# Sweep A score buffers in PSUM: from two to three in rotation, with the transpose of the running maxima rehoused

A Trainium2 kernel in raw Bass, reviewed for correctness before it was run.

## The reference

~~~python
import numpy as np
import jax
import jax.numpy as jnp
def _softmax(x, axis=-1):
    return jax.nn.softmax(x, axis=axis)
def _gelu(x):
    return jax.nn.gelu(x, approximate=True)
def _silu(x):
    return jax.nn.silu(x)
def _sigmoid(x):
    return jax.nn.sigmoid(x)
def _layernorm(x, axis=-1, eps=1e-05):
    m = jnp.mean(x, axis=axis, keepdims=True)
    v = jnp.var(x, axis=axis, keepdims=True)
    return (x - m) / jnp.sqrt(v + eps)
def _scatter_add(tgt, idx, src, axis=0):
    return tgt.at[idx].add(src)
def _segment_sum(src, seg, n):
    return jax.ops.segment_sum(src, seg, n)
kernel_name = 'mk_perceiver_d1_seqx_r4_6f04aa'
def setup_inputs(seed: int=0):
    np.random.seed(seed)
    _w = jnp.asarray
    def _rec_inputs():
        import jax
        import jax.numpy as jnp
        _rk = jax.random.key(seed)
        x = 7.22e-05 + 1 * jax.random.normal(jax.random.fold_in(_rk, 1), (1, 128, 1024), jnp.float32)
        _lenS = 128 - jax.random.randint(jax.random.fold_in(_rk, 7), (1,), 0, max(1, 128 // 4) + 1, jnp.int32)
        _lenS2 = 12544 - jax.random.randint(jax.random.fold_in(_rk, 8), (1,), 0, max(1, 12544 // 4) + 1, jnp.int32)
        _ctx_4096P = jax.random.normal(jax.random.fold_in(_rk, 11), (1, 16, 1024), jnp.float32)
        _ctx_4096c = jax.random.dirichlet(jax.random.fold_in(_rk, 511), 0.3 * jnp.ones((16,), jnp.float32), (1, 12544))
        _ctx_4096t = jnp.einsum('bsk,bkd->bsd', _ctx_4096c, _ctx_4096P)
        _ctx_4096t = _ctx_4096t * jax.lax.rsqrt(jnp.mean(jnp.square(_ctx_4096t)) + 1e-12) * 0.953939
        ctx_4096 = 4.13588e-05 + 0.999923 * (_ctx_4096t + 0.3 * jax.random.normal(jax.random.fold_in(_rk, 611), (1, 12544, 1024), jnp.float32))
        return (x, ctx_4096)
    x, ctx_4096 = _rec_inputs()
    def _L0_xattn_setup():
        import jax, jax.numpy as jnp
        import numpy as np
        DIM = 1024
        NUM_HEADS = 32
        NUM_KV_HEADS = 8
        HEAD_DIM = DIM // NUM_HEADS
        KV_DIM = DIM // (NUM_HEADS // NUM_KV_HEADS)
        B, S = (1, 512)
        key = jax.random.key(seed)
        ks = jax.random.split(key, 7)
        w_scale = DIM ** (-0.5)
        return {'query': jax.random.normal(ks[0], (B, S, DIM), jnp.float32), 'key': jax.random.normal(ks[1], (B, S, DIM), jnp.float32), 'value': jax.random.normal(ks[2], (B, S, DIM), jnp.float32), 'Wq': jax.random.normal(ks[3], (DIM, DIM), jnp.float32) * w_scale, 'Wk': jax.random.normal(ks[4], (DIM, KV_DIM), jnp.float32) * w_scale, 'Wv': jax.random.normal(ks[5], (DIM, KV_DIM), jnp.float32) * w_scale, 'Wo': jax.random.normal(ks[6], (DIM, DIM), jnp.float32) * w_scale}
    _L0_xattn_all = _L0_xattn_setup()
    _L0_xattn_in = {k: v for k, v in _L0_xattn_all.items() if k in ('Wq', 'Wk', 'Wv', 'Wo')}
    del _L0_xattn_all
    def _L0_attn_setup():
        import jax, jax.numpy as jnp
        import numpy as np
        N_STATE = 64
        SEQ_L = 1024
        BATCH, HCH = (16, 128)
        DT_MIN, DT_MAX = (0.001, 0.1)
        def _make_DPLR_HiPPO(N):
            P = np.sqrt(1 + 2 * np.arange(N))
            A = P[:, None] * P[None, :]
            A = np.tril(A) - np.diag(np.arange(N))
            nhippo = -A
            p = 0.5 * np.sqrt(2 * np.arange(1, N + 1) + 1.0)
            q = 2 * p
            S = nhippo + p[:, None] * q[None, :]
            Lambda, V = np.linalg.eig(S)
            Vc = V.conj().T
            p_t = Vc @ p
            q_t = Vc @ q.conj()
            return (Lambda, p_t, q_t, Vc)
        def _ri(z):
            return np.stack([z.real, z.imag], axis=-1).astype(np.float32)
        def _cplx(x_ri):
            return x_ri[..., 0] + 1j * x_ri[..., 1]
        def _s4_kernel(Lambda, p, q, B, Ct, step, L):
            Omega = jnp.exp(-2j * jnp.pi * (jnp.arange(L) / L))
            g = 2.0 / step * ((1.0 - Omega) / (1.0 + Omega))
            c = 2.0 / (1.0 + Omega)
            denom = g[:, None] - Lambda[None, :]
            cauchy = lambda v: (v[None, :] / denom).sum(-1)
            k00 = cauchy(Ct.conj() * B)
            k01 = cauchy(Ct.conj() * p)
            k10 = cauchy(q.conj() * B)
            k11 = cauchy(q.conj() * p)
            at_roots = c * (k00 - k01 * (1.0 / (1.0 + k11)) * k10)
            return jnp.fft.ifft(at_roots, L).real
        key = jax.random.key(seed)
        k_u, k_ct, k_b, k_d, k_ls = jax.random.split(key, 5)
        Lambda, p, q, Vc = _make_DPLR_HiPPO(N_STATE)
        u = jax.random.normal(k_u, (BATCH, HCH, SEQ_L), dtype=jnp.float32)
        Ct_ri = jax.random.normal(k_ct, (1, N_STATE, 2), dtype=jnp.float32) / np.sqrt(N_STATE)
        Bp = jax.random.normal(k_b, (N_STATE, 1), dtype=jnp.float32) / np.sqrt(N_STATE)
        D = jax.random.uniform(k_d, (1,), dtype=jnp.float32)
        log_step = jax.random.uniform(k_ls, (1,), dtype=jnp.float32, minval=np.log(DT_MIN), maxval=np.log(DT_MAX))
        return {'u': u, 'Lambda_ri': jnp.asarray(_ri(Lambda)), 'p_ri': jnp.asarray(_ri(p)), 'q_ri': jnp.asarray(_ri(q)), 'Vc_ri': jnp.asarray(_ri(Vc)), 'Ct_ri': Ct_ri, 'Bp': Bp, 'D': D, 'log_step': log_step}
    _L0_attn_all = _L0_attn_setup()
    _L0_attn_in = {k: v for k, v in _L0_attn_all.items() if k in ('Lambda_ri', 'p_ri', 'q_ri', 'Vc_ri', 'Ct_ri', 'Bp', 'D', 'log_step')}
    del _L0_attn_all
    def _L0_ffn_setup():
        import jax, jax.numpy as jnp
        import numpy as np
        BITS = 8
        EPS = 1e-08
        D_IN = 1024
        D_OUT = 1024
        def _quantize_maxabs(x, scale, bits, eps):
            qmax = 2 ** (bits - 1) - 1
            step = jnp.maximum(scale, eps) / qmax
            return jnp.clip(jnp.round(x / step), -qmax, qmax) * step
        key = jax.random.key(seed)
        k1, k2, k3 = jax.random.split(key, 3)
        hidden_states = jax.random.normal(k1, (4, 512, D_IN), dtype=jnp.float32)
        qmax = 2 ** (BITS - 1) - 1
        w = jax.random.normal(k2, (D_IN, D_OUT), dtype=jnp.float32) * 0.02
        w_scale = jnp.max(jnp.abs(w)) / qmax
        weight_quantized = jnp.clip(jnp.round(w / w_scale), -qmax, qmax) * w_scale
        bias = jax.random.normal(k3, (D_OUT,), dtype=jnp.float32) * 0.01
        x_scale = jnp.asarray(3.0, dtype=jnp.float32)
        return {'hidden_states': hidden_states, 'weight_quantized': weight_quantized, 'x_scale': x_scale, 'bias': bias}
    _L0_ffn_all = _L0_ffn_setup()
    _L0_ffn_in = {k: v for k, v in _L0_ffn_all.items() if k in ('weight_quantized', 'x_scale', 'bias')}
    del _L0_ffn_all
    return {'x': x, 'ctx_4096': ctx_4096, 'L0_xattn_Wq': _L0_xattn_in['Wq'], 'L0_xattn_Wk': _L0_xattn_in['Wk'], 'L0_xattn_Wv': _L0_xattn_in['Wv'], 'L0_xattn_Wo': _L0_xattn_in['Wo'], 'L0_attn_Lambda_ri': _L0_attn_in['Lambda_ri'], 'L0_attn_p_ri': _L0_attn_in['p_ri'], 'L0_attn_q_ri': _L0_attn_in['q_ri'], 'L0_attn_Vc_ri': _L0_attn_in['Vc_ri'], 'L0_attn_Ct_ri': _L0_attn_in['Ct_ri'], 'L0_attn_Bp': _L0_attn_in['Bp'], 'L0_attn_D': _L0_attn_in['D'], 'L0_attn_log_step': _L0_attn_in['log_step'], 'L0_ffn_weight_quantized': _L0_ffn_in['weight_quantized'], 'L0_ffn_x_scale': _L0_ffn_in['x_scale'], 'L0_ffn_bias': _L0_ffn_in['bias']}
def reference(x, ctx_4096, L0_xattn_Wq, L0_xattn_Wk, L0_xattn_Wv, L0_xattn_Wo, L0_attn_Lambda_ri, L0_attn_p_ri, L0_attn_q_ri, L0_attn_Vc_ri, L0_attn_Ct_ri, L0_attn_Bp, L0_attn_D, L0_attn_log_step, L0_ffn_weight_quantized, L0_ffn_x_scale, L0_ffn_bias):
    import jax
    import jax.numpy as jnp
    def _L0_xattn_ref(query, key, value, Wq, Wk, Wv, Wo):
        import jax, jax.numpy as jnp
        import numpy as np
        DIM = 1024
        NUM_HEADS = 32
        NUM_KV_HEADS = 8
        HEAD_DIM = DIM // NUM_HEADS
        KV_DIM = DIM // (NUM_HEADS // NUM_KV_HEADS)
        B, S = (1, 512)
        b, sq, _ = query.shape
        _, sk, _ = key.shape
        rep = NUM_HEADS // NUM_KV_HEADS
        q = (query @ Wq).reshape(b, sq, NUM_HEADS, HEAD_DIM).transpose(0, 2, 1, 3)
        k = (key @ Wk).reshape(b, sk, NUM_KV_HEADS, HEAD_DIM).transpose(0, 2, 1, 3)
        v = (value @ Wv).reshape(b, sk, NUM_KV_HEADS, HEAD_DIM).transpose(0, 2, 1, 3)
        k = jnp.repeat(k, rep, axis=1)
        v = jnp.repeat(v, rep, axis=1)
        scale = HEAD_DIM ** (-0.5)
        scores = jnp.einsum('bhqd,bhkd->bhqk', q, k) * scale
        probs = jax.nn.softmax(scores, axis=-1)
        out = jnp.einsum('bhqk,bhkd->bhqd', probs, v)
        out = out.transpose(0, 2, 1, 3).reshape(b, sq, DIM)
        return out @ Wo
    def _L0_attn_ref(u, Lambda_ri, p_ri, q_ri, Vc_ri, Ct_ri, Bp, D, log_step):
        import jax, jax.numpy as jnp
        import numpy as np
        N_STATE = 64
        SEQ_L = 1024
        BATCH, HCH = (16, 128)
        DT_MIN, DT_MAX = (0.001, 0.1)
        def _make_DPLR_HiPPO(N):
            P = np.sqrt(1 + 2 * np.arange(N))
            A = P[:, None] * P[None, :]
            A = np.tril(A) - np.diag(np.arange(N))
            nhippo = -A
            p = 0.5 * np.sqrt(2 * np.arange(1, N + 1) + 1.0)
            q = 2 * p
            S = nhippo + p[:, None] * q[None, :]
            Lambda, V = np.linalg.eig(S)
            Vc = V.conj().T
            p_t = Vc @ p
            q_t = Vc @ q.conj()
            return (Lambda, p_t, q_t, Vc)
        def _ri(z):
            return np.stack([z.real, z.imag], axis=-1).astype(np.float32)
        def _cplx(x_ri):
            return x_ri[..., 0] + 1j * x_ri[..., 1]
        def _s4_kernel(Lambda, p, q, B, Ct, step, L):
            Omega = jnp.exp(-2j * jnp.pi * (jnp.arange(L) / L))
            g = 2.0 / step * ((1.0 - Omega) / (1.0 + Omega))
            c = 2.0 / (1.0 + Omega)
            denom = g[:, None] - Lambda[None, :]
            cauchy = lambda v: (v[None, :] / denom).sum(-1)
            k00 = cauchy(Ct.conj() * B)
            k01 = cauchy(Ct.conj() * p)
            k10 = cauchy(q.conj() * B)
            k11 = cauchy(q.conj() * p)
            at_roots = c * (k00 - k01 * (1.0 / (1.0 + k11)) * k10)
            return jnp.fft.ifft(at_roots, L).real
        L = u.shape[-1]
        Lambda = _cplx(Lambda_ri)
        p = _cplx(p_ri)
        q = _cplx(q_ri)
        Vc = _cplx(Vc_ri)
        Ct = _cplx(Ct_ri).reshape(-1)
        B = (Vc @ Bp.astype(Vc.dtype)).reshape(-1)
        step = jnp.exp(log_step)[0]
        K = _s4_kernel(Lambda, p, q, B, Ct, step, L).astype(u.dtype)
        n = 2 * L
        y = jnp.fft.irfft(jnp.fft.rfft(u, n=n) * jnp.fft.rfft(K, n=n), n=n)[..., :L]
        return y + D[0] * u
    def _L0_ffn_ref(hidden_states, weight_quantized, x_scale, bias):
        import jax, jax.numpy as jnp
        import numpy as np
        BITS = 8
        EPS = 1e-08
        D_IN = 1024
        D_OUT = 1024
        def _quantize_maxabs(x, scale, bits, eps):
            qmax = 2 ** (bits - 1) - 1
            step = jnp.maximum(scale, eps) / qmax
            return jnp.clip(jnp.round(x / step), -qmax, qmax) * step
        orig_shape = hidden_states.shape[:-1]
        d = hidden_states.shape[-1]
        x_flat = hidden_states.reshape(-1, d)
        x_q = _quantize_maxabs(x_flat, x_scale, BITS, EPS).astype(weight_quantized.dtype)
        out = x_q @ weight_quantized
        out = out + bias.astype(out.dtype)[None, :]
        out = out.astype(hidden_states.dtype)
        return out.reshape(*orig_shape, weight_quantized.shape[1])
    x = x + _L0_xattn_ref(_layernorm(x, axis=-1), ctx_4096, ctx_4096, L0_xattn_Wq, L0_xattn_Wk, L0_xattn_Wv, L0_xattn_Wo)
    x = x + _L0_attn_ref(_layernorm(x, axis=-1), L0_attn_Lambda_ri, L0_attn_p_ri, L0_attn_q_ri, L0_attn_Vc_ri, L0_attn_Ct_ri, L0_attn_Bp, L0_attn_D, L0_attn_log_step)
    x = x + _L0_ffn_ref(_layernorm(x, axis=-1), L0_ffn_weight_quantized, L0_ffn_x_scale, L0_ffn_bias)
    return x
_drawn_inputs = setup_inputs
def setup_inputs(seed=0):
    import zlib
    import numpy as np
    out = dict(_drawn_inputs(seed))
    spreads = {}
    factors = {'L0_attn_Lambda_ri': 8.0,
     'L0_attn_p_ri': 8.0,
     'L0_attn_q_ri': 8.0,
     'L0_attn_Vc_ri': 8.0,
     'L0_attn_Ct_ri': 8.0,
     'L0_attn_Bp': 8.0,
     'L0_ffn_bias': 8.0}
    for name, (base, spread) in spreads.items():
        noise = np.random.default_rng([zlib.crc32(name.encode()), seed]).standard_normal(out[name].shape)
        drawn = base * np.exp(spread * noise) if base else spread * noise
        out[name] = jnp.asarray(drawn.astype(out[name].dtype))
    for name, factor in factors.items():
        out[name] = (out[name] * factor).astype(out[name].dtype)
    return out
~~~

## The kernel before

This version passed the check below.

Parts that the change does not touch are left out, as marked.

~~~python
from contextlib import ExitStack
import numpy as np
import concourse.bass as bass
from concourse import mybir
F32 = mybir.dt.float32
F32R = mybir.dt.float32r
ALU = mybir.AluOpType
ACT = mybir.ActivationFunctionType
AX = mybir.AxisListType
P = 128
DIM = 1024
CH = DIM // P
HEADS, KV_HEADS, HD = 32, 8, 32
REP = HEADS // KV_HEADS
KV = KV_HEADS * HD
SK = 12544
BLK = 256
TPB = BLK // P
NB = SK // BLK
UA = 2
UB = 2
PEELED = 12
STATES = 64
QMAX = 127.0
ROUND = 1.5 * 2.0 ** 23
SCALE = HD ** -0.5
QUADRANTS = 4
SQ = P // QUADRANTS
QD = DIM // QUADRANTS
ROWS_B = 3 * HD + 2
assert NB * BLK == SK and (NB - PEELED - 1) % UA == 0 and (NB - 1) % UB == 0 and PEELED % UA == 0
SLOTS = TPB * KV_HEADS
BANKS = [[2, 0, 4, 3, 1, 2, 0, 4, 3, 1, 2, 0, 4, 3, 1, 2], [0, 4, 3, 1, 2, 0, 4, 3, 1, 2, 4, 3, 0, 1, 4, 3]]
AHEAD = 5
DVE_RUNS = [[(0, 2), (2, 2), (4, 2), (8, 2), (10, 2), (12, 2)],
            [(0, 2), (2, 3), (5, 3), (8, 2), (10, 3), (13, 3)]]
NR = len(DVE_RUNS[0])
PE_SLOTS = [6, 7, 14, 15]
def run_of(slot, odd):
    return max(k for k, (first, _) in enumerate(DVE_RUNS[odd]) if first <= slot)
def since_last_use(slot, odd):
    both = BANKS[1 - odd] + BANKS[odd]
    at = SLOTS + slot
    return next(d for d in range(1, at + 1) if both[at - d] == both[at])
def build(nc, x, ctxt, wq, wk, wv, wo, lam, p_ri, q_ri, vc, ct, bp, dskip, log_step, wf, x_scale, bias,
          trig_lines, trig_parts, out):
    kt_dram = nc.dram_tensor("kt_dram", (NB, 2, 2, P, BLK), F32, kind="Internal").ap()
    v_dram = nc.dram_tensor("v_dram", (NB, P, TPB * KV), F32, kind="Internal").ap()
    kpad = nc.dram_tensor("kpad", (P + DIM,), F32, kind="Internal")
    with ExitStack() as top:
        def on(stack, name, shape, dt=F32):
            return stack.enter_context(nc.sbuf_tensor(name, shape, dt))
        def bank(stack, name, cols):
            return stack.enter_context(nc.psum_tensor(name, [P, cols], F32))
        def sem(name):
            return top.enter_context(nc.semaphore(name))
        xs = on(top, "xs", [P, DIM])
        hn = on(top, "hn", [P, DIM])
        qstack = on(top, "qstack", [P, HEADS * P], F32R)
        ident = on(top, "ident", [P, P])
        ones = on(top, "ones", [P, HD])
        mrun = on(top, "mrun", [P, HEADS])
        mneg = on(top, "mneg", [HEADS, 2, P], F32R)
        stats = on(top, "stats", [P, 2, 6])
        mv = on(top, "mv", [P, 2])
# ... lines 66 to 84 left out
        warm = on(top, "warm", [1, 1])
        with ExitStack() as early:
            wqs = on(early, "wqs", [P, CH, DIM // 2])
            hT = on(early, "hT", [P, CH, P])
            s4w = on(early, "s4w", [STATES, 2, DIM])
            s4m = on(early, "s4m", [STATES, 2, DIM])
            vcs = on(early, "vcs", [STATES, STATES, 2])
            bps = on(early, "bps", [STATES, STATES])
            vcb = on(early, "vcb", [STATES, STATES, 2])
        kst = [on(top, f"kst{i}", [P, KV_HEADS, BLK], F32R) for i in range(UB)]
        vst = [on(top, f"vst{i}", [P, TPB, KV]) for i in range(UB)]
        gt = on(top, "gt", [P, DIM])
        xb = on(top, "xb", [P, DIM])
        biasb = on(top, "biasb", [P, DIM])
        attn = on(top, "attn", [P, 2, REP, P])
        lrec = on(top, "lrec", [P, DIM])
        aT = on(top, "aT", [P, CH, P])
        with ExitStack() as sa:
            wkv_hi = on(sa, "wkv_hi", [P, CH, 2 * KV], F32R)
            wkv_lo = on(sa, "wkv_lo", [P, CH, 2 * KV], F32R)
            with ExitStack() as weights:
                wkv = on(weights, "wkv", [P, CH, 2 * KV])
            with ExitStack() as s4:
                lines = on(s4, "lines", [STATES, 3, DIM])
            on(sa, "place_of_wkv", [P, CH, 2 * KV])
            cin = [on(sa, f"cin{i}", [P, BLK // SQ, QD]) for i in range(2)]
            cT = on(sa, "cT", [P, CH, BLK])
            k_hi = [on(sa, f"k_hi{i}", [P, 2, BLK], F32R) for i in range(2)]
            k_lo = [on(sa, f"k_lo{i}", [P, 2, BLK], F32R) for i in range(2)]
            v_out = [on(sa, f"v_out{i}", [P, TPB * KV]) for i in range(2)]
            qbd = on(sa, "qbd", [P, 2, 4, REP * P], F32R)
            mxb = [on(sa, f"mxb{i}", [P, HEADS]) for i in range(2)]
            c_hi = [on(sa, f"c_hi{i}", [P, CH, BLK], F32R) for i in range(2)]
            c_lo = [on(sa, f"c_lo{i}", [P, CH, BLK], F32R) for i in range(2)]
            mps = bank(sa, "mps", 512)
            bank(sa, "unused", 512)
            kps = bank(sa, "kps", 512)
            vps = bank(sa, "vps", 512)
            sps = [bank(sa, f"sps{i}", 1024) for i in range(2)]
        with ExitStack() as sb:
            with ExitStack() as exponentials:
                prob = on(exponentials, "prob", [P, SLOTS * 512])
            wf_hi = on(sb, "wf_hi", [P, CH, DIM], F32R)
            lacc = on(sb, "lacc", [P, KV_HEADS * 512])
            wos = on(sb, "wos", [P, 2, REP, DIM])
            wf_lo = on(sb, "wf_lo", [P, CH, DIM], F32R)
            lpart = on(sb, "lpart", [P, 512])
            nT = on(sb, "nT", [P, CH, P], F32R)
            po = bank(sb, "po", 1024)
            sc = bank(sb, "sc", 5 * 512)
            lps = bank(sb, "lps", 512)
        d_wq_left, d_wq_right = sem("d_wq_left"), sem("d_wq_right")
        d_x, d_small, d_lines = sem("d_x"), sem("d_small"), sem("d_lines")
        d_wkv = [sem(f"d_wkv{i}") for i in range(4)]
        d_ctx = [sem(f"d_ctx{i}") for i in range(2)]
        d_ko = [sem(f"d_ko{i}") for i in range(2)]
        d_vo = [sem(f"d_vo{i}") for i in range(2)]
        d_k = [sem(f"d_k{i}") for i in range(UB)]
        d_v = [sem(f"d_v{i}") for i in range(UB)]
        d_q, d_trig = sem("d_q"), sem("d_trig")
        d_m, d_z, d_kp, d_g, d_out = sem("d_m"), sem("d_z"), sem("d_kp"), sem("d_g"), sem("d_out")
        d_wo, d_wf, d_fin = sem("d_wo"), sem("d_wf"), sem("d_fin")
        identity, consts = sem("identity"), sem("consts")
# ... lines 148 to 156 left out
        v_filled, v_done = sem("v_filled"), sem("v_done")
        s_filled, s_maxed, run_maxed = sem("s_filled"), sem("s_maxed"), sem("run_maxed")
        mT_filled, m_hi_done, m_done = sem("mT_filled"), sem("m_hi_done"), sem("m_done")
        step_exp, b_ready, s4_w, cau_filled, cau_copied, s4_b, ker_filled, ker_done = (
            sem("step_exp"), sem("b_ready"), sem("s4_w"), sem("cau_filled"), sem("cau_copied"), sem("s4_b"),
# ... lines 162 to 172 left out
        def load_ctx(eng, b, par):
            src = ctxt[0].rearrange("(b p g) (i d) -> b i p g d", p=SQ, g=BLK // SQ, i=QUADRANTS)[b]
            for i in range(QUADRANTS):
                eng.dma_start(cin[par][SQ * i:SQ * i + SQ, :, :], src[i]).then_inc(d_ctx[par], 16)
        def c_half(t, half):
            return t[:, 4 * half:4 * half + 4, :].rearrange("p c t -> p (c t)")
        def weight_part(t, s):
            return t[:, 4 * (s % 2):4 * (s % 2) + 4, KV * (s // 2):KV * (s // 2) + KV]
        def query_rows(part, half, r):
            return qstack[HD * part:HD * part + HD, :].rearrange("d (a g r q) -> d a g r q", a=2, g=4, r=REP)[:, half, :, r, :]
        def query_psum(half, r):
            return sps[0][HD * r:HD * r + HD, 512 * half:512 * half + 512].rearrange("d (g q) -> d g q", g=4)
        def score_bank(slot, odd):
            return sc[:, 512 * BANKS[odd][slot]:512 * BANKS[odd][slot] + 512]
        def sweep_a_loop(eng, step):
            with eng.Fori(0, (NB - PEELED - 1) // UA) as i:
                for j in range(UA):
                    step(i * UA + (PEELED + j), i + PEELED // UA, j)
        ONE_BEHIND = [[(-1, g)] for g in range(8)]
        NONE = [[] for _ in range(8)]
        TWO_BLOCKS = [[(-2, 2 * g), (-2, 2 * g + 1)] for g in range(4)] + [[(-1, 2 * g), (-1, 2 * g + 1)] for g in range(4)]
        CATCH_UP = [[(-1, 2 * g), (-1, 2 * g + 1)] for g in range(4)] + [[(0, 2 * g), (0, 2 * g + 1)] for g in range(4)]
        TURN_AFTER = {1: 0, 3: 1}
# ... lines 196 to 198 left out
        def _(sp):
# ... lines 200 to 246 left out
            for b in range(1, PEELED):
                step(b, b // UA, b % UA)
                if b == 1:
                    sp.wait_ge(q_hi_done, 2 * REP)
                    sp.dma_start(qstack[HD:2 * HD, :].bitcast(F32), qstack[0:HD, :].bitcast(F32)).then_inc(d_q, 16)
                    for r in range(3):
# ... lines 253 to 267 left out
            for part in range(2):
                r = 3 * HD + part
                sp.dma_start(qstack[r:r + 1, :].bitcast(F32), mneg[:, part, :].bitcast(F32)).then_inc(d_m, 16)
            sp.wait_ge(d_ko[0], 32 * ((NB + 1) // 2))
            sp.wait_ge(d_vo[0], 16 * ((NB + 1) // 2))
# ... lines 273 to 282 left out
            for b in range(8):
                r, a = b // 2, b % 2
                next_kv(b, b % UB)
                sp.dma_start(wos[HD * r:HD * r + HD, a, :, :],
                             wo.rearrange("(a r h d) n -> a r d h n", a=2, r=4, h=REP)[a, r]).then_inc(d_wo, 16)
            with sp.Fori(0, CH // UB) as i:
                for j in range(UB):
# ... lines 290 to 302 left out
        def _(pool):
# ... lines 304 to 326 left out
            TT, TS, STT = pool.tensor_tensor, pool.tensor_scalar, pool.scalar_tensor_tensor
# ... lines 328 to 371 left out
            link(pool.tensor_copy(v2a, v1i))
            TS(v2b, v1r, -1.0, None, ALU.mult).then_inc(s4_w, 1)
            split(8, 0)
            pool.wait_ge(cau_copied, 1)
# ... lines 376 to 427 left out
        def _(act):
# ... lines 429 to 440 left out
            for s in range(4):
                act.wait_ge(d_wkv[s], 16)
                act.activation(weight_part(wkv_hi, s), weight_part(wkv, s), ACT.Copy).then_inc(w_hi_done, 1)
            def step(b, turn, par, last=False, queries=False, norm=None):
                nxt = 1 - par
                if not last:
                    split_hi(b + 1, 0, nxt)
                if queries:
                    query_hi(0)
                    query_hi(1)
                act.wait_ge(k_filled, b + 1)
                if not (isinstance(b, int) and b < 2):
                    act.wait_ge(s_filled, (b - 1) * KV_HEADS)
                    act.wait_ge(d_ko[par], 32 * turn)
                act.activation(k_hi[par][:, :, :].rearrange("p h t -> p (h t)"), kps[:, :], ACT.Copy)\
                   .then_inc(k_hi_done, 1)
                if not last:
                    split_hi(b + 1, 1, nxt)
                if norm:
                    square_root(norm)
                act.wait_ge(v_filled, b + 1)
                if not (isinstance(b, int) and b < 2):
                    act.wait_ge(d_vo[par], 16 * turn)
                act.activation(v_out[par][:, :], vps[:, :], ACT.Copy).then_inc(v_done, 1)
            def query_hi(half):
                act.wait_ge(q_filled, half + 1)
                for r in range(REP):
                    act.activation(query_rows(0, half, r), query_psum(half, r), ACT.Copy).then_inc(q_hi_done, 1)
            step(0, 0, 0, norm=1)
            act.wait_ge(hT_filled, 1)
            act.activation(hT[:, :, :].rearrange("p c t -> p (c t)"), sps[1][:, :], ACT.Copy).then_inc(hT_ready, 1)
            act.wait_ge(d_small, 16 * 9)
            act.activation(s4e[:, 0:1], s4n[:, 3:4], ACT.Exp, scale=-1.0).then_inc(step_exp, 1)
# ... lines 474 to 479 left out
            act.activation(ksb[:, :], kps[:, 0:8], ACT.Copy).then_inc(ker_done, 1)
            def exps(b, odd, first=False):
                for slot in range(SLOTS):
                    act.wait_ge(sc_filled, b * SLOTS + (slot + 1))
                    if not first:
                        by_pe = odd and slot in PE_SLOTS
                        act.wait_ge(pv_done, b * 4 + (0 if by_pe else slot // 4 + 1 - 4))
                        act.wait_ge(sum_done, b * NR + (run_of(slot, 1 - odd) + 1 - NR))
                    act.activation(prob[:, 512 * slot:512 * slot + 512], score_bank(slot, odd), ACT.Exp, scale=SCALE)\
                       .then_inc(exp_done, 1)
            exps(0, 0, first=True)
# ... lines 491 to 507 left out
        def _(pe):
            def proj(b, seg, par):
                if seg == 0 and not (isinstance(b, int) and b == 0):
                    pe.wait_ge(k_lo_done, b)
                if seg == 4 and not (isinstance(b, int) and b == 0):
                    pe.wait_ge(v_done, b)
                if seg < 2:
                    pe.wait_ge(c_lo_done, 2 * b + (seg + 1))
                if isinstance(b, int) and b == 0 and seg in (0, 1, 4, 5):
                    pe.wait_ge(w_lo_done, 2 * (seg // 4) + seg % 2 + 1)
                half = (seg // 2) % 2
                for c in range(4 * (seg % 2), 4 * (seg % 2) + 4):
                    if seg < 4:
                        cols = slice(P * half, P * half + P)
                        dst = kps[:, BLK * half:BLK * half + BLK]
                        ops = [(wkv_hi[:, c, cols], c_hi[par][:, c, :]), (wkv_hi[:, c, cols], c_lo[par][:, c, :]),
                               (wkv_lo[:, c, cols], c_hi[par][:, c, :])]
                    else:
                        rows = slice(P * half, P * half + P)
                        dst = vps[:, KV * half:KV * half + KV]
                        ops = [(c_hi[par][:, c, rows], wkv_hi[:, c, KV:]), (c_hi[par][:, c, rows], wkv_lo[:, c, KV:]),
                               (c_lo[par][:, c, rows], wkv_hi[:, c, KV:])]
                    for n, (stationary, moving) in enumerate(ops):
                        last = pe.matmul(dst, stationary, moving, start=(c == 0 and n == 0), stop=(c == CH - 1 and n == 2))
                if seg == 3:
                    last.then_inc(k_filled, 1)
                if seg == 7:
                    last.then_inc(v_filled, 1)
            def score(b, g, par, early=False):
                if g == 0:
                    pe.wait_ge(k_hi_done, b + 1)
                if not (early and g < 2):
                    pe.wait_ge(s_maxed, b * KV_HEADS + (g - 1))
                for r in range(REP):
                    last = pe.matmul(sps[g % 2][:, BLK * r:BLK * r + BLK], qbd[:, g // 4, g % 4, P * r:P * r + P],
                                     k_hi[par][:, g // 4, :], start=True, stop=True)
                last.then_inc(s_filled, 1)
            def step(b, turn, par, scores=ONE_BEHIND, last=False, after_cau=False, queries=False):
                nxt = 1 - par
                for seg in range(8):
                    if queries and seg == 1:
                        transpose_h()
                    if queries and seg == 2:
                        project_queries()
                    proj(b, seg, par)
                    if after_cau and seg == 1:
                        pe.wait_ge(cau_copied, 1)
                    for back, g in scores[seg]:
                        score(b + back, g, (par + back) % 2, early=isinstance(b, int) and b + back == 0)
            def transpose_h():
                pe.wait_ge(h_ready, 1)
                for c in range(CH):
                    last = pe.transpose(sps[1][:, P * c:P * c + P], hn[:, P * c:P * c + P], ident[:, :])
                last.then_inc(hT_filled, 1)
            def project_queries():
                pe.wait_ge(hT_ready, 1)
                for j in range(CH):
                    w, arrived = ((wqs, d_wq_left), (wkv, d_wq_right))[j // 4]
                    if j % 4 == 0:
                        pe.wait_ge(arrived, 16)
                    for c in range(CH):
                        last = pe.matmul(sps[0][:, P * j:P * j + P], w[:, c, P * (j % 4):P * (j % 4) + P], hT[:, c, :],
                                         start=(c == 0), stop=(c == CH - 1))
                    if j % 4 == 3:
# ... lines 572 to 575 left out
            pe.wait_ge(qbd_done, 8)
            pe.wait_ge(q_done, 2 * REP)
            step(2, 1, 0, scores=TWO_BLOCKS)
            for b in range(3, 8):
                step(b, b // UA, b % UA)
            pe.wait_ge(s4_w, 1)
            pe.wait_ge(s_maxed, 7 * KV_HEADS)
            for a in range(CH):
                for ri in range(2):
                    last = pe.matmul(sps[1][:, 8 * a:8 * a + 8], s4w[:, ri, P * a:P * a + P], s4v[:, ri, :],
                                     start=(ri == 0), stop=(ri == 1))
            last.then_inc(cau_filled, 1)
            step(8, 4, 0, after_cau=True)
            for b in range(9, PEELED):
                step(b, b // UA, b % UA)
            sweep_a_loop(pe, step)
            step(NB - 1, (NB - 1) // UA, 0, scores=CATCH_UP, last=True)
            pe.wait_ge(s4_b, 1)
            pe.wait_ge(k_lo_done, NB)
            pe.wait_ge(d_lines, 16)
            for ri in range(2):
                last = pe.matmul(kps[:, 0:8], parts[:, 144 + P * ri:144 + P * ri + P], be2[:, ri, :, 0],
                                 start=(ri == 0), stop=(ri == 1))
            last.then_inc(ker_filled, 1)
            pe.wait_ge(run_maxed, NB)
            pe.transpose(mps[0:HEADS, 0:P], mrun[:, :], ident[:, :]).then_inc(mT_filled, 1)
            pe.wait_ge(m_done, 1)
            pe.wait_ge(ker_done, 1)
            pe.wait_ge(v_done, NB)
            pe.wait_ge(consts, 3)
            pe.wait_ge(d_m, 32)
            pe.wait_ge(d_q, 16)
            def slot_scores(b, slot, odd, turn, first=False):
                if slot == 0:
                    pe.wait_ge(d_k[odd], 48 * (turn + 1))
                if not (first and slot < 5):
                    pe.wait_ge(exp_done, b * SLOTS + (slot + 1 - since_last_use(slot, odd)))
                t, g = slot // KV_HEADS, slot % KV_HEADS
                pe.matmul(score_bank(slot, odd), kst[odd][0:ROWS_B, g, P * t:P * t + P],
                          qstack[0:ROWS_B, 512 * g:512 * g + 512], start=True, stop=True).then_inc(sc_filled, 1)
            def probs_values(b, quad, odd, turn, first=False, last_block=False):
                pe.wait_ge(exp_done, b * SLOTS + 4 * (quad + 1))
                if quad == 0:
                    pe.wait_ge(d_v[odd], 16 * (turn + 1))
                t, half = quad // 2, quad % 2
                flags = {"start": first and t == 0, "stop": last_block and t == TPB - 1, "skip_group_check": True}
                for g4 in range(4):
                    g, at = 4 * half + g4, 512 * (4 * quad + g4)
                    last = pe.matmul(po[HD * g4:HD * g4 + HD, 512 * half:512 * half + 512],
                                     vst[odd][:, t, HD * g:HD * g + HD], prob[:, at:at + 512], **flags)
                if quad == 3 and not odd:
                    for n, slot in enumerate(PE_SLOTS):
                        last = pe.matmul(lps[HD * n:HD * n + HD, :], ones[:, :], prob[:, 512 * slot:512 * slot + 512],
                                         start=first, stop=False, skip_group_check=True)
                last.then_inc(pv_done, 1)
            def step_b(b, odd, turn, turn_next, first=False, last=False):
                for slot in range(SLOTS):
                    if slot + AHEAD < SLOTS:
                        slot_scores(b, slot + AHEAD, odd, None, first=first)
                    elif not last:
                        slot_scores(b + 1, slot + AHEAD - SLOTS, 1 - odd, turn_next)
                    if slot % 4 == 3:
                        probs_values(b, slot // 4, odd, turn, first=first, last_block=last)
            for slot in range(AHEAD):
                slot_scores(0, slot, 0, 0, first=True)
# ... lines 641 to 644 left out
            step_b(NB - 2, 1, (NB - 2) // 2, (NB - 1) // 2)
            step_b(NB - 1, 0, (NB - 1) // 2, None, last=True)
            for half in range(2):
                pe.wait_ge(sum_done, NR * NB)
# ... lines 649 to 653 left out
            pe.wait_ge(d_wo, 128)
            order = [(0, r, n) for r in range(REP) for n in range(2)] + [(1, r, n) for n in range(2) for r in range(REP)]
            for a, r, n in order:
                if (r % 2, n) == (0, 0):
                    pe.wait_ge(attn_done, 2 * a + r // 2 + 1)
                last = pe.matmul(wo_out[:, 512 * n:512 * n + 512], attn[:, a, r, :], wos[:, a, r, 512 * n:512 * n + 512],
                                 start=(a + r == 0), stop=(a == 1 and r == REP - 1))
                if a == 1 and r == REP - 1:
                    last.then_inc(wo_done, 1)
            def transpose_half(half):
                for c in range(4 * half, 4 * half + 4):
                    last = pe.transpose(turned[:, P * c:P * c + P], hn[:, P * c:P * c + P], ident[:, :])
                return last
            for half in range(2):
                pe.wait_ge(u_ready, half + 1)
                transpose_half(half).then_inc(uT_filled, 1)
            pe.wait_ge(d_g, 16)
            for half in range(2):
                pe.wait_ge(uT_ready, half + 1)
                chunks = [c for c in range(CH) if P * c < 512 * (half + 1)]
                for c in chunks:
                    lo = max(512 * half, P * c)
                    last = pe.matmul(conv_out[:, lo:512 * (half + 1)], aT[:, c, :],
                                     gt[:, lo - P * c:512 * (half + 1) - P * c], start=(c == 0), stop=(c == chunks[-1]),
# ... lines 678 to 683 left out
            for half, n in ((0, 0), (0, 1), (1, 0), (1, 1)):
                pe.wait_ge(nT_ready, half + 1)
                for c in range(4 * half, 4 * half + 4):
                    for w in (wf_hi, wf_lo):
                        last = pe.matmul(po[:, 512 * n:512 * n + 512], nT[:, c, :], w[:, c, 512 * n:512 * n + 512],
                                         start=(c == 0 and w is wf_hi), stop=(c == CH - 1 and w is wf_lo))
                if half:
                    last.then_inc(wf_done, 1)
        @block.vector
        def _(dve):
# ... lines 694 to 698 left out
            def chunks(t, reverse=False):
                v = t[:, :].rearrange("p (c i) -> p c i", i=P)
                return v[:, :, ::-1] if reverse else v
            def deviation():
                link(dve.bn_aggr(mv[:, :], stats[:, :, :].rearrange("p a b -> p (a b)")))
                norms[0] += 1
                dve.tensor_scalar(rstd[:, :], mv[:, 1:2], 1e-5, None, ALU.add).then_inc(var_ready, 1)
                dve.wait_ge(std_ready, norms[0])
                link(dve.reciprocal(rstd[:, :], rstd[:, :]))
            dve.memset(mrun[:, :], -3.0e38)
            dve.memset(qbd[:, :, :, :].bitcast(F32), 0.0).then_inc(qbd_zero, 1)
            def turn_half(b, half, turn, par):
                if half == 0:
                    dve.wait_ge(d_ctx[par], 64 * (turn + 1))
                if not (isinstance(b, int) and b == 0):
                    dve.wait_ge(c_lo_done, 2 * b + (half - 1))
                dve.transpose(cT[:, 4 * half:4 * half + 4, :].rearrange("p c (g q) -> p c g q", q=SQ),
                              cin[par][:, :, :].rearrange("p g (q c) -> p c g q", c=CH)[:, 4 * half:4 * half + 4, :, :])\
                   .then_inc(c_turned, 1)
            turn_half(0, 0, 0, 0)
            turn_half(0, 1, 0, 0)
            for s in range(4):
                dve.wait_ge(w_hi_done, s + 1)
                dve.tensor_tensor(weight_part(wkv_lo, s), weight_part(wkv, s), weight_part(wkv_hi, s).bitcast(F32),
                                  ALU.subtract).then_inc(w_lo_done, 1)
            def quad_max(b, g, par):
                dve.wait_ge(s_filled, b * KV_HEADS + (g + 1))
                dve.tensor_reduce(mxb[par][:, REP * g:REP * g + REP],
                                  sps[g % 2][:, :].rearrange("p (r t) -> p r t", r=REP), AX.X, ALU.max)\
                   .then_inc(s_maxed, 1)
            def running(b, par):
                dve.wait_ge(s_maxed, (b + 1) * KV_HEADS)
                if not (isinstance(b, int) and b == 0):
                    dve.wait_ge(run_maxed, b)
                dve.tensor_tensor(mrun[:, :], mrun[:, :], mxb[par][:, :], ALU.max).then_inc(run_maxed, 1)
            def step(b, turn, par, scores=ONE_BEHIND, last=False, invert=False, queries=None):
                nxt = 1 - par
                for seg in range(8):
                    if invert and seg % 2:
                        dve.wait_ge(s4_sq, 1)
                        cols = slice(DIM // 8 * (seg - 1), DIM // 8 * (seg + 1))
                        dve.reciprocal(s4m[:, 0, cols], s4m[:, 0, cols]).then_inc(s4_inv, 1)
                    if queries and seg == 2:
                        queries()
                    if seg == 4:
                        dve.wait_ge(k_hi_done, b + 1)
                        if not (isinstance(b, int) and b < 2):
                            dve.wait_ge(d_ko[par], 32 * turn)
                        dve.tensor_tensor(k_lo[par][:, :, :].rearrange("p h t -> p (h t)"), kps[:, :],
                                          k_hi[par][:, :, :].rearrange("p h t -> p (h t)").bitcast(F32),
                                          ALU.subtract).then_inc(k_lo_done, 1)
                    for back, g in scores[seg]:
                        quad_max(b + back, g, (par + back) % 2)
                        if g == KV_HEADS - 1:
                            running(b + back, (par + back) % 2)
                    if not last and seg in TURN_AFTER:
                        turn_half(b + 1, TURN_AFTER[seg], turn + par, nxt)
            step(0, 0, 0, scores=NONE)
# ... lines 757 to 763 left out
            link(dve.tensor_tensor(vcb[:, :, :], vcs[:, :, :],
                                   bass.AP(tensor=bps, offset=0, ap=[[STATES, STATES], [1, STATES], [0, 2]]), ALU.mult))
            dve.tensor_reduce(s4y[:, 0:2], vcb[:, :, :].rearrange("p m r -> p r m"), AX.X, ALU.add).then_inc(b_ready, 1)
            link(dve.tensor_scalar(stp[:, :], xsc[:, :], 1e-8, 1.0 / QMAX, ALU.max, ALU.mult))
            link(dve.reciprocal(stp_inv[:, :], stp[:, :]))
            def queries_ready():
                dve.wait_ge(qbd_zero, 1)
                for half in range(2):
                    dve.wait_ge(q_hi_done, REP * (half + 1))
                    for g4 in range(4):
                        dve.tensor_copy(qbd[HD * g4:HD * g4 + HD, half, g4, :],
                                        qstack[0:HD, 512 * (4 * half + g4):512 * (4 * half + g4) + 512]).then_inc(qbd_done, 1)
                    for r in range(REP):
                        dve.tensor_tensor(query_rows(2, half, r), query_psum(half, r), query_rows(0, half, r).bitcast(F32),
                                          ALU.subtract).then_inc(q_done, 1)
            step(1, 0, 1, scores=NONE, queries=queries_ready)
            step(2, 1, 0, scores=TWO_BLOCKS)
            step(3, 1, 1)
            step(4, 2, 0)
            step(5, 2, 1)
            step(6, 3, 0, invert=True)
            step(7, 3, 1)
            dve.wait_ge(cau_filled, 1)
            dve.tensor_copy(cau[:, :, :].rearrange("p a k -> p (a k)"), sps[1][:, 0:64]).then_inc(cau_copied, 1)
            step(8, 4, 0)
            dve.wait_ge(s4_sq, 2)
            dve.reciprocal(g1[:, 8, 0:8], g1[:, 8, 0:8]).then_inc(s4_inv, 1)
            for b in range(9, PEELED):
                step(b, b // UA, b % UA)
            sweep_a_loop(dve, step)
            step(NB - 1, (NB - 1) // UA, 0, scores=CATCH_UP, last=True)
            dve.wait_ge(mT_filled, 1)
            dve.tensor_scalar(mneg[:, 0, :], mps[0:HEADS, 0:P], -1.0, None, ALU.mult).then_inc(m_hi_done, 1)
            dve.wait_ge(m_hi_done, 1)
            dve.scalar_tensor_tensor(out=mneg[:, 1, :], in0=mps[0:HEADS, 0:P], scalar=-1.0,
                                     in1=mneg[:, 0, :].bitcast(F32), op0=ALU.mult, op1=ALU.subtract).then_inc(m_done, 1)
            def sums(b, odd, first=False):
                for k, (slot, n) in enumerate(DVE_RUNS[odd]):
                    at = 512 * (slot % KV_HEADS)
                    acc = lacc[:, at:at + 512 * n]
                    new = prob[:, 512 * slot:512 * (slot + n)]
                    dve.wait_ge(exp_done, b * SLOTS + (slot + n))
                    if first and k == 0:
                        dve.memset(lacc[:, 512 * 6:], 0.0).then_inc(lacc_zero, 1)
                    if first and slot < KV_HEADS:
                        dve.tensor_copy(acc, new).then_inc(sum_done, 1)
                        continue
                    dve.wait_ge(sum_done, b * NR + (k - 1))
                    dve.tensor_tensor(acc, acc, new, ALU.add).then_inc(sum_done, 1)
            sums(0, 0, first=True)
            dve.wait_ge(lacc_zero, 1)
            with dve.Fori(0, (NB - 1) // UB) as i:
                for j in range(UB):
                    sums(i * UB + (1 + j), (1 + j) % 2)
            for half in range(2):
                dve.wait_ge(l_filled, half + 1)
                dve.wait_ge(pv_done, 4 * NB)
                if half:
                    dve.wait_ge(lps_moved, 1)
                    link(dve.tensor_tensor(lpart[2 * HD:, :], lps[2 * HD:, :], lpart[2 * HD:, :], ALU.add))
                    link(dve.tensor_tensor(sc[2 * HD:, 2048:], sc[2 * HD:, 2048:], lpart[2 * HD:, :], ALU.add))
                for at in (0, 256):
                    cols = slice(512 * half + at, 512 * half + at + 256)
                    link(dve.reciprocal(lrec[:, cols], sc[:, 2048 * half + at:2048 * half + at + 256]))
                    dve.tensor_tensor(attn[:, half, at // P:at // P + 2, :].rearrange("p r q -> p (r q)"), po[:, cols],
                                      lrec[:, cols], ALU.mult).then_inc(attn_done, 1)
            def split_wf(chunks):
# ... lines 831 to 842 left out
            def normalised(half, reverse=False):
                cols = slice(512 * half, 512 * half + 512)
                return dve.tensor_scalar(chunks(hn[:, cols], reverse), chunks(xb[:, cols]), mv[:, 0:1], rstd[:, 0:1],
                                         ALU.subtract, ALU.mult)
            split_wf(range(4))
# ... lines 848 to 855 left out
            for half in range(2):
# ... lines 857 to 859 left out
                link(dve.tensor_scalar(hn[:, cols], hn[:, cols], ROUND, QMAX, ALU.subtract, ALU.min))
                dve.tensor_scalar(hn[:, cols], hn[:, cols], -QMAX, None, ALU.max).then_inc(n_ready, 1)
            dve.wait_ge(d_fin, 16)
            link(dve.tensor_tensor(xb[:, :], xb[:, :], biasb[:, :], ALU.add))
# ... lines 864 to 868 left out
NAMES = ['x', 'ctx_4096', 'L0_xattn_Wq', 'L0_xattn_Wk', 'L0_xattn_Wv', 'L0_xattn_Wo', 'L0_attn_Lambda_ri',
         'L0_attn_p_ri', 'L0_attn_q_ri', 'L0_attn_Vc_ri', 'L0_attn_Ct_ri', 'L0_attn_Bp', 'L0_attn_D',
         'L0_attn_log_step', 'L0_ffn_weight_quantized', 'L0_ffn_x_scale', 'L0_ffn_bias']
def trig_tables():
# ... lines 873 to 875 left out
    a, pp, r = np.arange(8), np.arange(P), np.arange(8)
    l = P * a[None, :] + pp[:, None]
    tw = 2 * np.pi * l[:, None, :] * r[None, :, None] / DIM
    dft = 2 * np.pi * pp[:, None] * np.arange(P)[None, :] / P
    parts = np.concatenate([1 + c[l], s[l], np.cos(tw).reshape(P, 64), np.sin(tw).reshape(P, 64),
                            2 * np.cos(dft) / DIM, -2 * np.sin(dft) / DIM], axis=1)
    return lines.astype(np.float32), parts.astype(np.float32)
def kernel(**inputs):
    import concourse.bacc as _bacc
# ... lines 885 to 889 left out
    for name, a in given:
        arrays[f"in_{name}"] = a
        args.append(nc.dram_tensor(f"in_{name}", a.shape, mybir.dt.from_np(a.dtype), kind="ExternalInput").ap())
    args.append(nc.dram_tensor("out_0", (1, P, DIM), F32, kind="ExternalOutput").ap())
    build(nc, *args)
    r = _run(nc, [arrays], core_ids=[0])
    return r.results[0]["out_0"]
~~~

## The change

The change gives the first sweep a third two-bank PSUM buffer for attention scores, so that TensorE can run up to three quads ahead of the maxima on VectorE instead of two. A table over an even and an odd block, `QUAD_BUFFER`, names the buffer of each quad. `quads_ago` derives from that table how far back a buffer was last used and sets the wait on `s_maxed`. The two banks needed come from dropping `mps` and the unused bank, and the closing transpose of `mrun` goes into `vps`, whose value projections are over by then.

~~~diff
--- before.py
+++ after.py
@@ -37,8 +37,13 @@
 NR = len(DVE_RUNS[0])
 PE_SLOTS = [6, 7, 14, 15]
 def run_of(slot, odd):
     return max(k for k, (first, _) in enumerate(DVE_RUNS[odd]) if first <= slot)
+QUAD_BUFFER = [[0, 1, 2, 0, 1, 2, 0, 1], [2, 0, 1, 2, 0, 1, 2, 1]]
+def quads_ago(g, odd):
+    both = QUAD_BUFFER[1 - odd] + QUAD_BUFFER[odd]
+    at = KV_HEADS + g
+    return next(d for d in range(1, at + 1) if both[at - d] == both[at])
 def since_last_use(slot, odd):
     both = BANKS[1 - odd] + BANKS[odd]
     at = SLOTS + slot
     return next(d for d in range(1, at + 1) if both[at - d] == both[at])
@@ -115,13 +120,11 @@
             qbd = on(sa, "qbd", [P, 2, 4, REP * P], F32R)
             mxb = [on(sa, f"mxb{i}", [P, HEADS]) for i in range(2)]
             c_hi = [on(sa, f"c_hi{i}", [P, CH, BLK], F32R) for i in range(2)]
             c_lo = [on(sa, f"c_lo{i}", [P, CH, BLK], F32R) for i in range(2)]
-            mps = bank(sa, "mps", 512)
-            bank(sa, "unused", 512)
             kps = bank(sa, "kps", 512)
             vps = bank(sa, "vps", 512)
-            sps = [bank(sa, f"sps{i}", 1024) for i in range(2)]
+            sps = [bank(sa, f"sps{i}", 1024) for i in range(3)]
         with ExitStack() as sb:
             with ExitStack() as exponentials:
                 prob = on(exponentials, "prob", [P, SLOTS * 512])
             wf_hi = on(sb, "wf_hi", [P, CH, DIM], F32R)
@@ -535,12 +538,13 @@
                     last.then_inc(v_filled, 1)
             def score(b, g, par, early=False):
                 if g == 0:
                     pe.wait_ge(k_hi_done, b + 1)
-                if not (early and g < 2):
-                    pe.wait_ge(s_maxed, b * KV_HEADS + (g - 1))
+                ago = quads_ago(g, par)
+                if not (early and g < ago):
+                    pe.wait_ge(s_maxed, b * KV_HEADS + (g + 1 - ago))
                 for r in range(REP):
-                    last = pe.matmul(sps[g % 2][:, BLK * r:BLK * r + BLK], qbd[:, g // 4, g % 4, P * r:P * r + P],
+                    last = pe.matmul(sps[QUAD_BUFFER[par][g]][:, BLK * r:BLK * r + BLK], qbd[:, g // 4, g % 4, P * r:P * r + P],
                                      k_hi[par][:, g // 4, :], start=True, stop=True)
                 last.then_inc(s_filled, 1)
             def step(b, turn, par, scores=ONE_BEHIND, last=False, after_cau=False, queries=False):
                 nxt = 1 - par
@@ -597,9 +601,9 @@
                 last = pe.matmul(kps[:, 0:8], parts[:, 144 + P * ri:144 + P * ri + P], be2[:, ri, :, 0],
                                  start=(ri == 0), stop=(ri == 1))
             last.then_inc(ker_filled, 1)
             pe.wait_ge(run_maxed, NB)
-            pe.transpose(mps[0:HEADS, 0:P], mrun[:, :], ident[:, :]).then_inc(mT_filled, 1)
+            pe.transpose(vps[0:HEADS, 0:P], mrun[:, :], ident[:, :]).then_inc(mT_filled, 1)
             pe.wait_ge(m_done, 1)
             pe.wait_ge(ker_done, 1)
             pe.wait_ge(v_done, NB)
             pe.wait_ge(consts, 3)
@@ -723,9 +727,9 @@
                                   ALU.subtract).then_inc(w_lo_done, 1)
             def quad_max(b, g, par):
                 dve.wait_ge(s_filled, b * KV_HEADS + (g + 1))
                 dve.tensor_reduce(mxb[par][:, REP * g:REP * g + REP],
-                                  sps[g % 2][:, :].rearrange("p (r t) -> p r t", r=REP), AX.X, ALU.max)\
+                                  sps[QUAD_BUFFER[par][g]][:, :].rearrange("p (r t) -> p r t", r=REP), AX.X, ALU.max)\
                    .then_inc(s_maxed, 1)
             def running(b, par):
                 dve.wait_ge(s_maxed, (b + 1) * KV_HEADS)
                 if not (isinstance(b, int) and b == 0):
@@ -792,11 +796,11 @@
                 step(b, b // UA, b % UA)
             sweep_a_loop(dve, step)
             step(NB - 1, (NB - 1) // UA, 0, scores=CATCH_UP, last=True)
             dve.wait_ge(mT_filled, 1)
-            dve.tensor_scalar(mneg[:, 0, :], mps[0:HEADS, 0:P], -1.0, None, ALU.mult).then_inc(m_hi_done, 1)
+            dve.tensor_scalar(mneg[:, 0, :], vps[0:HEADS, 0:P], -1.0, None, ALU.mult).then_inc(m_hi_done, 1)
             dve.wait_ge(m_hi_done, 1)
-            dve.scalar_tensor_tensor(out=mneg[:, 1, :], in0=mps[0:HEADS, 0:P], scalar=-1.0,
+            dve.scalar_tensor_tensor(out=mneg[:, 1, :], in0=vps[0:HEADS, 0:P], scalar=-1.0,
                                      in1=mneg[:, 0, :].bitcast(F32), op0=ALU.mult, op1=ALU.subtract).then_inc(m_done, 1)
             def sums(b, odd, first=False):
                 for k, (slot, n) in enumerate(DVE_RUNS[odd]):
                     at = 512 * (slot % KV_HEADS)
~~~

## The check

The check is the build for the chip, then a run in the instruction-level simulator with its race detector on. The run must end, and the outputs must be finite and agree with the reference within bounds. The ways it can end:

A. it passes
B. a data race: two accesses to the same memory (SBUF, PSUM or DRAM) that nothing orders, a PSUM bank conflict among them
C. a semaphore race: a wait that different increments can meet, or an increment or clear that is not ordered with a wait and can change what the wait sees
D. deadlock or hang: instructions wait on each other for ever, whether the build finds the cycle, the simulator stops, or the run times out
E. NaN or inf turns up in an output or on the way
F. wrong values: finite, but they differ from the reference by more than the check allows
G. a read of memory that was never written or still holds another tile's data, or an access out of bounds
H. the build refuses the kernel: no space, an operand or instruction that the hardware rules do not allow, or a check of the builder such as low-precision accumulation
I. the chip stops the program with an error

## The review, before the run

**PSUM space.** Sweep A now holds `kps` (bank 0), `vps` (bank 1) and `sps` 0 to 2 (banks 2-3, 4-5, 6-7). That is exactly the eight banks that the Trainium skill's PSUM page gives.

**Rotation.** An even block uses 0,1,2,0,1,2,0,1 and an odd block uses 2,0,1,2,0,1,2,1.
- `quads_ago` gives 4,2,4,3,3,3,3,3 for even and 3,3,3,3,3,3,3,2 for odd.
- Quad N = 8b+g needs the maximum of quad N−ago, so `s_maxed >= 8b + (g + 1 - ago)` is exact.
- Block 0 skips the wait for g = 0, 1, 2. At g = 3 it waits for 1. Correct.
- `PEELED` is 12, so `j` is the parity in the loop, and block 48 is even. PE and DVE both pass `(par + back) % 2`, so they agree on the buffer.
- No wait is tighter than before, so no new deadlock arises.

**Other users of `sps`.**
- `transpose_h` writes `sps[1]`; PE waits for `hT_ready` later.
- The query projection in `sps[0]` is covered by `pe.wait_ge(q_done, 2 * REP)` before `step(2, ...)`. `sps[2]` has no earlier user.
- `cau` writes `sps[1]` after `s_maxed >= 56`, which covers blocks 0 to 6. In step 8, block 7 takes buffer 2 in segment 0 and buffer 0 after the `cau_copied` wait in segment 1. Buffer 1 first comes in segment 2. Safe.

**Sweep B aliases.** `po` now lies on `kps`/`vps`, and `sc` and `lps` lie on the three score buffers. `m_done`, `ker_done`, `v_done >= NB`, `k_lo_done >= NB` and `run_maxed >= NB` all precede the first sweep B matmul. Safe.

**`vps` at the end of sweep A: the least trusted place.** The new write is `pe.transpose(vps[0:HEADS, 0:P], mrun[:, :], ident[:, :])`. The last earlier access to `vps` is ACT's `act.activation(v_out[par][:, :], vps[:, :], ACT.Copy).then_inc(v_done, 1)` for block 48. It reads all 128 partitions and 512 columns, so it covers the 32 by 128 area being overwritten.

What PE has waited for before the transpose:
- `v_done >= 48`, from segment 4 of block 48. That covers copies 0 to 47 only; NB is 49.
- `k_hi_done >= 49`, from score g = 0 of block 48. In ACT's program the `k_hi` copy comes before the `v_out` copy, so it proves nothing about the latter.
- `s4_b` and `d_lines`, which belong to the S4 setup and its tables.
- `k_lo_done >= 49`, which follows from `k_hi_done` and the K projection.
- `run_maxed >= 49`, which is DVE's chain through `s_filled` and `s_maxed`. DVE never waits for `v_done`.

`pe.wait_ge(v_done, NB)` does exist, but three lines after the transpose. `ker_done`, which ACT raises after its last `v_out` copy, is also waited for only after it. While the transpose had its own bank `mps`, that order was harmless. Now ACT's read and PE's write of the same bytes have no semaphore path between them.

By time, the copy probably ends first. It takes about 0.6 µs from `v_filled`, while PE must still score quads 6 and 7 and DVE must reduce 1024 columns for each. That is luck of timing, and a race detector that follows semaphores does not credit it. DVE's later reads of `vps` follow only `mT_filled`, so they too are unordered with ACT's read in that bank. Had the copy been late, V rows of the last block would be corrupted. Moving the `v_done` wait above the transpose would close this.

**Numerics, layouts, dtypes.** The maxima are over the same values, the fp32 transpose is unchanged, and `vps` is wide enough.

Chances: A 0.09, B 0.85, C 0.01, D 0.01, E 0.01, F 0.01, G 0.01, H 0.01, I 0.00.
Forecast: B

## The result

The version failed with a data race.

~~~text
PsumBankConflict: PSUM bank conflict (core 0): PE WRITE(vps) and the earlier Activation READ(vps) both use PSUM bank 1, partitions 0-31, and nothing orders them: the earlier instruction is Activation instruction #212 and engine PE is only synchronized with Activation instructions through #211. Two engines may not access one 2048-byte PSUM bank within the same 32-partition quadrant at the same time, reads included and whether or not their bytes overlap (here partitions 0-127 on Activation and 0-31 on PE): the bank is one single-ported RAM per partition and the hardware does not arbitrate. On trn2 the NEFF runs to completion and NRT reports TRAINIUM_NC_ERROR_TYPE_PSUM_COLLISION (NRT_EXEC_COMPLETED_WITH_ERR, code 1004), a colliding read can return corrupted data and a colliding Activation or DVE write is mostly dropped; measured for every pairing of a PE write, an Activation read or write and a DVE read or write in one block, clean across quadrants and across banks. Order the two with a semaphore wait, or put them on different banks. (neuron-cc's scheduler fences such pairs, in a pass concourse does not run; Tile serializes the accesses to each PSUM bank.)
Prior Instruction I-1070 : ACT Activation wait:S[d_vo0]>=384 out=[dt.float32@v_out0_set:[[512, 128], [1, 512]]] in=[dt.float32@vps_set:[[512, 128], [1, 512]], 0, 1, 0] func=ActivationFunctionType.Copy  update:S[v_done]++1
Current Instruction I-3658 :  PE Matmult wait:S[run_maxed]>=49 out=[dt.float32@vps_set:[[512, 32], [1, 128]]] in=[dt.float32@ident_set:[[128, 128], [1, 128]], dt.float32@mrun_set:[[32, 128], [1, 32]]] start_tensor_calc=True stop_tensor_calc=True is_transpose=True tile_size=(128, 32) tile_position=(0, 0)  update:S[mT_filled]++1
~~~

## The repair

A later version passed the same check. Against the failing version:

~~~diff
--- before.py
+++ after.py
@@ -596,18 +596,19 @@
             step(NB - 1, (NB - 1) // UA, 0, scores=CATCH_UP, last=True)
             pe.wait_ge(s4_b, 1)
             pe.wait_ge(k_lo_done, NB)
             pe.wait_ge(d_lines, 16)
             for ri in range(2):
                 last = pe.matmul(kps[:, 0:8], parts[:, 144 + P * ri:144 + P * ri + P], be2[:, ri, :, 0],
                                  start=(ri == 0), stop=(ri == 1))
             last.then_inc(ker_filled, 1)
             pe.wait_ge(run_maxed, NB)
+            pe.wait_ge(v_done, NB)
             pe.transpose(vps[0:HEADS, 0:P], mrun[:, :], ident[:, :]).then_inc(mT_filled, 1)
             pe.wait_ge(m_done, 1)
             pe.wait_ge(ker_done, 1)
             pe.wait_ge(v_done, NB)
             pe.wait_ge(consts, 3)
             pe.wait_ge(d_m, 32)
             pe.wait_ge(d_q, 16)
             def slot_scores(b, slot, odd, turn, first=False):
                 if slot == 0:
~~~

## Why

**The fault.** The change moved the closing transpose of the maxima into a bank that ACT may still be reading:

`pe.transpose(vps[0:HEADS, 0:P], mrun[:, :], ident[:, :]).then_inc(mT_filled, 1)`

With `kps` first and `vps` second in the new layout, `vps` is PSUM bank 1, as the message says. Its last reader in sweep A is ACT's copy for block 48:

`act.activation(v_out[par][:, :], vps[:, :], ACT.Copy).then_inc(v_done, 1)`

The message identifies that copy. It carries `wait:S[d_vo0]>=384` and writes `v_out0`. The wait is `16 * turn`, so turn is 24, and parity 0 with turn 24 is block 48, the last of the 49. The later instruction is a transpose into 32 partitions and 128 columns of `vps`, with `wait:S[run_maxed]>=49`.

**Why nothing orders them.** Before the transpose, PE's waits give the following.
- `pe.wait_ge(v_done, b)` at segment 4 of block 48 needs 48 increments. ACT raises `v_done` once per block, so this covers the copies of blocks 0 to 47.
- `pe.wait_ge(k_hi_done, b + 1)` for the scores of block 48 needs 49. In ACT's `step` the `k_hi` copy stands before the `v_out` copy, so it says nothing of the latter.
- `pe.wait_ge(run_maxed, NB)` follows DVE, whose chain runs through `s_filled` and `s_maxed`. No DVE line shown waits for `v_done`.

So PE knows ACT's progress only up to a point before the last `v_out` copy. That is the message's "only synchronized with Activation instructions through #211", one short of #212.

The wait that would serve, `pe.wait_ge(v_done, NB)`, already existed, but below the transpose, after `m_done` and `ker_done`. In the version before, the transpose wrote `mps`, a bank of its own, so the late wait only had to protect sweep B's reuse of the banks. Moving the destination moved the hazard above the wait.

**The repair.** One line is added directly above the transpose: `pe.wait_ge(v_done, NB)`. `v_done` reaches 49 only when the copy of block 48 has completed, because that copy itself carries the 49th increment. PE's write then comes after ACT's read.

This is a cure and not merely a way to quiet the checker: it adds the missing dependency on the real producer of the event. DVE's two reads of `vps` follow `mT_filled`, so they are now ordered behind ACT as well.

The wait did not hang in the passing run. The copy's own waits are for `v_filled` at 49, which PE raises in segment 7 of block 48, earlier in PE's own order, and, through `d_vo0`, for stores of earlier blocks.

The old `pe.wait_ge(v_done, NB)` further down remains and is now redundant. `QUAD_BUFFER`, `quads_ago` and the third score buffer are untouched by the repair, and the repaired version passed with them, so the rotation itself is not the fault; the third buffer matters here in that its banks displaced `mps`.

**Not settled.** The run stopped at the conflict, so no output of the failing version was seen. Whether the two accesses overlapped in the simulator's time is not shown either; the message reports missing order only.

## On a chip

It could do harm: the Trainium skill's PSUM page says that two engines on one bank and quadrant at once raise `PSUM_COLLISION`, with wrong data for colliding readers. The code adds a second harm, since the transpose overwrites partitions 0-31, columns 0-127 of the value projection that ACT may not yet have copied. Whether the two would meet in practice is not shown; by the work left on PE and DVE the copy would probably end first, but it also waits on a DMA through `d_vo[par]`, and no wait shown makes PE hold back for it (not run).

## The review in hindsight

The review was right, in both the place and the letter. The deciding step was to list what PE had waited for before the transpose and to put a number to each: "`v_done >= 48`, from segment 4 of block 48. That covers copies 0 to 47 only; NB is 49." It then closed the indirect routes one at a time, noting that the `k_hi` copy precedes the `v_out` copy in ACT's order and that DVE never waits for `v_done`.

It also saw that the right wait existed three lines too late and had been harmless while `mps` was a separate bank, and it named in substance the repair that was later made, which added a second wait instead of moving the old one. It did not let the likely timing stand in for an order. The rotation of the three score buffers, which it worked through and cleared, was confirmed by the repaired version passing with the same table.

## What to carry to other kernels

When a change gives a short-lived result a new home in an existing buffer, list each engine's last access to that buffer and find, for each, what orders the new write behind it, such as a wait that stands above that write. A wait of the right name and value further down does not count. Check the last trip by number: with trips counted from 0 and one increment a trip, a wait for `b` inside a loop covers the trips before the current one, so a write that follows the final reader needs a wait for the full count, or another wait, an explicit drain or a barrier that covers that reader. In PSUM apply this per bank and quadrant, reads included, as the Trainium skill's PSUM page asks.
